# A change to a kernel

A Trainium2 kernel in Tile for eight cores. Each change is traced through the code before it is run; then its result is given, and at the end why.

## The inputs

From the reference program:

~~~python
kernel_name = 'mk_recurrent_d2_jaxref_r8_69b37c'
~~~

The reference program's inputs, by name, type and shape, before any split over the cores:

~~~text
L0_attn_x: bfloat16 [8, 512, 128]
L0_attn_Wq: bfloat16 [128, 128]
L0_attn_bq: bfloat16 [128]
L0_attn_Wk: bfloat16 [128, 128]
L0_attn_bk: bfloat16 [128]
L0_attn_Wv: bfloat16 [128, 128]
L0_attn_bv: bfloat16 [128]
L0_ffn_gate: bfloat16 [128, 8]
L0_ffn_W1: bfloat16 [8, 128, 256]
L0_ffn_b1: bfloat16 [8, 256]
L0_ffn_W2: bfloat16 [8, 256, 128]
L0_ffn_b2: bfloat16 [8, 128]
L1_attn_norm_w: bfloat16 [128]
L1_attn_in_proj_w: bfloat16 [512, 128]
L1_attn_conv_w: bfloat16 [256, 4]
L1_attn_conv_b: bfloat16 [256]
L1_attn_x_proj_w: bfloat16 [40, 256]
L1_attn_dt_proj_w: bfloat16 [256, 8]
L1_attn_dt_proj_b: bfloat16 [256]
L1_attn_A_log: bfloat16 [256, 16]
L1_attn_D: bfloat16 [256]
L1_attn_out_proj_w: bfloat16 [128, 256]
L1_ffn_centroids: bfloat16 [8, 128]
L1_ffn_gamma: bfloat16 [8, 128]
L1_ffn_beta: bfloat16 [8, 128]
L1_ffn_W1: bfloat16 [8, 512, 128]
L1_ffn_b1: bfloat16 [8, 512]
L1_ffn_W2: bfloat16 [8, 128, 512]
L1_ffn_b2: bfloat16 [8, 128]
~~~

## The kernel

This version passes the check below.

~~~python
import concourse.bass as bass
from concourse import mybir
from concourse.masks import make_identity
from contextlib import ExitStack
F32 = mybir.dt.float32
BF = mybir.dt.bfloat16
HF = mybir.dt.float16
AF = mybir.ActivationFunctionType
OP = mybir.AluOpType
AX = mybir.AxisListType
EPS = 1e-5
NEG = -1.0e30
T, D, TB = 512, 128, 4
E0, H0 = 8, 256
E1, F1 = 8, 512
DI, NS = 256, 16
def input_shard_spec():
    return {"L0_attn_x": (("core_a", "core_b", "hbm"), None, None)}
def kernel(tc, ins, outs):
    nc = tc.nc
    V, S, G, PE, SP = nc.vector, nc.scalar, nc.gpsimd, nc.tensor, nc.sync
    out = outs[0]
    with ExitStack() as ctx:
        cst = ctx.enter_context(tc.tile_pool(name="cst", bufs=1))
        wk = ctx.enter_context(tc.tile_pool(name="wk", bufs=1))
        rot = ctx.enter_context(tc.tile_pool(name="rot", bufs=4))
        pp = ctx.enter_context(tc.tile_pool(name="pp", bufs=1, space=bass.MemoryType.PSUM))
        flip, solo = [0], [False]
        def ps(name, tag=None, shape=(128, 512), dt=F32):
            if tag is None:
                flip[0] += 1
                tag = "pa" if solo[0] or flip[0] % 2 else "pb"
            bufs = {"pa": 3, "pb": 3, "acc": 2}[tag]
            return pp.tile(list(shape), dt, name=name, tag=tag, bufs=bufs)
        def sb(shape, dt, name, tag=None):
            return wk.tile(shape, dt, name=name, tag=tag or name)
        def con(shape, dt, name):
            return cst.tile(shape, dt, name=name)
        def mm(o, a, b, start=True, stop=True):
            PE.matmul(o, lhsT=a, rhs=b, start=start, stop=stop, skip_group_check=True)
        ctx.enter_context(tc.manual_schedule())
        S.preload_act_table_set("exp_and_others")
        wrm = con([128, T], BF, "wrm")
        V.memset(wrm[:], 0.0)
        def zpad(n, name, eng=V):
            t = con([128, n], BF, name)
            eng.memset(t[:], 0.0)
            return t
        vecs = zpad(128, "vecs")
        b20 = zpad(128, "b20")
        bvr = zpad(128, "bvr")
        idb = con([128, 128], BF, "idb")
        make_identity(nc, idb[:])
        cgb = zpad(128, "cgb")
        xpn = zpad(DI, "xpn")
        cbr = zpad(DI, "cbr")
        b11 = zpad(F1, "b11")
        b21 = zpad(128, "b21")
        nhalf = con([128, 4], F32, "nhalf")
        V.memset(nhalf[:], -0.5)
        xb = sb([128, TB, D], BF, "xb")
        gateb, wq, wkk, wv = con([128, E0], BF, "gateb"), con([128, 128], BF, "wq"), con([128, 128], BF, "wkk"), con([128, 128], BF, "wv")
        bqc = con([128, 1], BF, "bqc")
        w10 = con([128, E0, H0], BF, "w10")
        w20 = con([128, E0, 2, 128], BF, "w20")
        winp = con([128, 4, 128], BF, "winp")
        cwb = con([128, 2, 4], BF, "cwb")
        wout = con([128, DI], BF, "wout")
        dtp = con([128, 2, 8], BF, "dtp")
        alog = con([128, 2, NS], BF, "alog")
        w11t = con([128, 1, E1 * F1], BF, "w11t")
        w21t = con([128, 4, E1 * 128], BF, "w21t")
        SP.dma_start(out=xb[:].rearrange("p (h q) d -> p h (q d)", h=2), in_=ins["L0_attn_x"][0, :, :].rearrange("(h p q) d -> p h (q d)", h=2, q=2))
        S.dma_start(out=gateb[:], in_=ins["L0_ffn_gate"][:, :])
        SP.dma_start(out=wkk[:], in_=ins["L0_attn_Wk"][:, :])
        S.dma_start(out=wq[:], in_=ins["L0_attn_Wq"][:, :])
        S.dma_start(out=bqc[:], in_=ins["L0_attn_bq"][:].rearrange("(h o) -> h o", o=1))
        S.dma_start(out=wv[:], in_=ins["L0_attn_Wv"][:, :])
        G.dma_start(out=vecs[0:16, :], in_=ins["L0_ffn_b1"][:, :].rearrange("e (j h) -> (e j) h", h=128))
        G.dma_start(out=vecs[16:17, :], in_=ins["L1_attn_norm_w"][:].rearrange("(o h) -> o h", o=1))
        G.dma_start(out=vecs[17:19, :], in_=ins["L1_attn_dt_proj_b"][:].rearrange("(o h) -> o h", o=2))
        G.dma_start(out=vecs[19:21, :], in_=ins["L1_attn_D"][:].rearrange("(o h) -> o h", o=2))
        for q in range(2):
            SP.dma_start(out=w10[:, q * 4:q * 4 + 4, :], in_=ins["L0_ffn_W1"][q * 4:q * 4 + 4, :, :].rearrange("e d h -> d e h"))
        ones = con([128, T], BF, "ones")
        V.memset(ones[:], 1.0)
        SP.dma_start(out=bvr[0:1, :], in_=ins["L0_attn_bv"][:].rearrange("(o h) -> o h", o=1))
        SP.dma_start(out=cwb[:], in_=ins["L1_attn_conv_w"][:, :].rearrange("(i e) k -> e i k", e=128))
        SP.dma_start(out=cgb[0:8, :], in_=ins["L1_ffn_centroids"][:, :])
        SP.dma_start(out=cgb[8:16, :], in_=ins["L1_ffn_gamma"][:, :])
        SP.dma_start(out=cgb[16:24, :], in_=ins["L1_ffn_beta"][:, :])
        SP.dma_start(out=xpn[0:40, :], in_=ins["L1_attn_x_proj_w"][:, :])
        SP.dma_start(out=winp[:], in_=ins["L1_attn_in_proj_w"][:, :].rearrange("(i e) d -> e i d", e=128))
        SP.dma_start(out=dtp[:], in_=ins["L1_attn_dt_proj_w"][:, :].rearrange("(i e) k -> e i k", e=128))
        SP.dma_start(out=b20[0:8, :], in_=ins["L0_ffn_b2"][:, :])
        for q in range(2):
            SP.dma_start(out=w20[:, q * 4:q * 4 + 4, :, :], in_=ins["L0_ffn_W2"][q * 4:q * 4 + 4, :, :].rearrange("e (j h) d -> h e j d", h=128))
        SP.dma_start(out=wout[:], in_=ins["L1_attn_out_proj_w"][:, :])
        SP.dma_start(out=alog[:], in_=ins["L1_attn_A_log"][:, :].rearrange("(i e) k -> e i k", e=128))
        SP.dma_start(out=cbr[0:1, :], in_=ins["L1_attn_conv_b"][:].rearrange("(o h) -> o h", o=1))
        SP.dma_start(out=b11[0:8, :], in_=ins["L1_ffn_b1"][:, :])
        SP.dma_start(out=b21[0:8, :], in_=ins["L1_ffn_b2"][:, :])
        SP.dma_start_transpose(out=w11t[:], in_=ins["L1_ffn_W1"][:, :, :].rearrange("e f d -> (e f) d"))
        SP.dma_start_transpose(out=w21t[:], in_=ins["L1_ffn_W2"][:, :, :].rearrange("e d f -> (e d) f"))
        idh = con([128, 128], HF, "idh")
        G.tensor_copy(idh[:], idb[:])
        def warm(n, N=512):
            p = ps("pwarm", "pa" if solo[0] else "acc")
            for _ in range(n):
                mm(p[:, 0:N], wrm[:, 0:128], wrm[:, 0:N])
        warm(5)
        def stats(dst, src, nm, tbs):
            st = sb([128, len(tbs), 6], F32, nm + "st%d" % tbs[0])
            for k, t in enumerate(tbs):
                V.bn_stats(st[:, k, :], src[:, t, :])
            for k, t in enumerate(tbs):
                V.bn_aggr(dst[:, t, :], st[:, k, :])
        mv0 = sb([128, TB, 2], F32, "mv0")
        stats(mv0, xb, "l0", range(TB))
        r0 = sb([128, TB], F32, "r0")
        ve0 = sb([128, TB], F32, "ve0")
        V.tensor_scalar(ve0[:], mv0[:, :, 1], EPS, None, op0=OP.add)
        G.tensor_tensor(r0[:], ve0[:], nhalf[:], op=OP.pow)
        negi = con([128, 128], BF, "negi")
        G.tensor_scalar(negi[:], idb[:], NEG, 1.0, op0=OP.mult, op1=OP.mult)
        id2 = con([128, 128, 2], HF, "id2")
        G.tensor_copy(id2[:], idb[:].unsqueeze(2).to_broadcast([128, 128, 2]))
        pxr = ps("pxr")
        for t in range(TB):
            mm(pxr[:, t * 128:(t + 1) * 128], xb[:, t, :], idb[:])
        warm(3, 256)
        xtr = sb([128, T], BF, "xtr")
        S.copy(xtr[:], pxr[:])
        xn = sb([128, TB, D], HF, "xn")
        for t in range(TB):
            V.tensor_scalar(xn[:, t, :], xb[:, t, :], mv0[:, t, 0:1], r0[:, t:t + 1], op0=OP.subtract, op1=OP.mult)
        plg = ps("plg")
        for t in range(TB):
            mm(plg[:, t * 8:t * 8 + 8], xtr[:, t * 128:(t + 1) * 128], gateb[:])
        mm(plg[:, 32:40], ones[:, 0:128], gateb[:])
        pm = ps("pm")
        mm(pm[:, 0:128], wq[:], wkk[:])
        mm(pm[:, 128:129], wkk[:], bqc[:])
        mqk = con([128, 128], HF, "mqk")
        S.mul(mqk[:], pm[:, 0:128], 1.0 / 128)
        ccol = con([128, 1], F32, "ccol")
        S.mul(ccol[:], pm[:, 128:129], 1.0 / 128)
        warm(4, 256)
        pxt = ps("pxt")
        for t in range(TB):
            mm(pxt[:, t * 128:(t + 1) * 128], xn[:, t, :], idh[:])
        xnt = sb([128, T], HF, "xnt")
        S.copy(xnt[:, 0:256], pxt[:, 0:256])
        V.tensor_copy(xnt[:, 256:512], pxt[:, 256:512])
        pm2 = ps("pm2")
        mm(pm2[:, 256:384], wv[:], idb[:])
        mm(pm2[:, 384:512], vecs[:], idb[:])
        vcol = con([128, 24], F32, "vcol")
        V.tensor_copy(vcol[:], pm2[:, 384:408])
        wvt = con([128, 128], HF, "wvt")
        S.copy(wvt[:], pm2[:, 256:384])
        def b3(a):
            return a.unsqueeze(2).to_broadcast([128, TB, 8])
        def gating():
            lg = sb([128, TB, 8], F32, "lg")
            V.tensor_tensor(lg[:], plg[:, 32:40].unsqueeze(1).to_broadcast([128, TB, 8]), b3(mv0[:, :, 0]), op=OP.mult)
            V.tensor_tensor(lg[:], plg[:, 0:32].rearrange("p (t e) -> p t e", e=8), lg[:], op=OP.subtract)
            m1 = sb([128, TB], F32, "m1")
            V.tensor_reduce(m1[:], lg[:], axis=AX.X, op=OP.max)
            dl = sb([128, TB, 8], F32, "dl")
            V.tensor_tensor(dl[:], lg[:], b3(m1[:]), op=OP.subtract)
            V.tensor_tensor(dl[:], dl[:], b3(r0[:]), op=OP.mult)
            ex0 = sb([128, TB, 8], F32, "ex0")
            S.activation(ex0[:], dl[:], AF.Exp)
            eq = sb([128, TB, 8], F32, "eq")
            V.tensor_scalar(eq[:], dl[:], 0.0, NEG, op0=OP.is_ge, op1=OP.mult)
            V.tensor_tensor(eq[:], eq[:], dl[:], op=OP.add)
            m2 = sb([128, TB], F32, "m2")
            V.tensor_reduce(m2[:], eq[:], axis=AX.X, op=OP.max)
            mk = sb([128, TB, 8], F32, "mk")
            V.tensor_tensor(mk[:], dl[:], b3(m2[:]), op=OP.is_ge)
            yield
            V.tensor_tensor(mk[:], mk[:], ex0[:], op=OP.mult)
            ssum = sb([128, TB], F32, "ssum")
            V.tensor_reduce(ssum[:], mk[:], axis=AX.X, op=OP.add)
            zsum = sb([128, TB], F32, "zsum")
            V.tensor_reduce(zsum[:], ex0[:], axis=AX.X, op=OP.add)
            V.scalar_tensor_tensor(ssum[:], zsum[:], 1e-12, ssum[:], op0=OP.mult, op1=OP.max)
            V.reciprocal(ssum[:], ssum[:])
            V.tensor_tensor(wgt[:], mk[:], b3(ssum[:]), op=OP.mult)
            V.tensor_copy(wgp[:, :, 0:8], wgt[:])
            yield
        wgt = sb([128, TB, 8], F32, "wgt")
        wgp = sb([128, TB, 128], HF, "wgp")
        G.memset(wgp[:], 0.0)
        ohp = sb([128, TB, 128], HF, "ohp")
        amp = sb([128, TB, 128], HF, "amp")
        G.memset(ohp[:], 0.0)
        G.memset(amp[:], 0.0)
        cdg = con([128, 2, 4, 128], BF, "cdg")
        cw32 = con([128, 2, 4], F32, "cw32")
        G.tensor_copy(cw32[:], cwb[:])
        for i in range(2):
            for k in range(4):
                G.tensor_scalar(cdg[:, i, k, :], idb[:], cw32[:, i, k:k + 1], 1.0, op0=OP.mult, op1=OP.mult)
        ddg = con([128, 2, 128], HF, "ddg")
        for i in range(2):
            G.tensor_scalar(ddg[:, i, :], idb[:], vcol[:, 19 + i:20 + i], 0.5, op0=OP.mult, op1=OP.mult)
        cvw = con([128, 2, 4, 128], HF, "cvw")
        zw, wot = con([128, 2, 128], HF, "zw"), con([128, 2, 128], HF, "wot")
        xpt = con([128, 2, 128], HF, "xpt")
        dtpt = con([128, DI], BF, "dtpt")
        cgt = con([128, 24], F32, "cgt")
        centh = con([128, 8], BF, "centh")
        wdt = con([128, 2, DI], HF, "wdt")
        dtpp = con([128, 2, 128], BF, "dtpp")
        G.memset(dtpp[:], 0.0)
        G.tensor_copy(dtpp[:, :, 0:8], dtp[:])
        xpz = con([128, DI], BF, "xpz")
        G.memset(xpz[:], 0.0)
        G.tensor_copy(xpz[0:8, :], xpn[0:8, :])
        G.memset(xpt[:], 0.0)
        def prep1():
            for i in range(2):
                p = ps("pcw")
                mm(p[:], winp[:, i, :], cdg[:, i, :, :].rearrange("p k d -> p (k d)"))
                V.tensor_scalar(cvw[:, i, :, :].rearrange("p k d -> p (k d)"), p[:], vcol[:, 16:17], None, op0=OP.mult)
        def prep2():
            p = ps("pzw")
            for i in range(2):
                mm(p[:, i * 128:(i + 1) * 128], winp[:, 2 + i, :], idb[:])
                mm(p[:, 256 + i * 128:384 + i * 128], wout[:, i * 128:(i + 1) * 128], idb[:])
            S.mul(zw[:].rearrange("p i d -> p (i d)"), p[:, 0:256], vcol[:, 16:17])
            S.mul(wot[:].rearrange("p i d -> p (i d)"), p[:, 256:512], 0.5)
            p = ps("pxp")
            for i in range(2):
                mm(p[:, i * 128:(i + 1) * 128], xpn[:, i * 128:(i + 1) * 128], idb[:])
                mm(p[:, 256 + i * 128:384 + i * 128], dtpp[:, i, :], idb[:])
            S.copy(dtpt[:], p[:, 256:512])
            S.mul(xpt[:, :, 0:40], p[:, 0:256].rearrange("p (i d) -> p i d", d=128)[:, :, 0:40], 0.5)
        def prep3():
            p = ps("pwd")
            for i in range(2):
                mm(p[:, i * 256:(i + 1) * 256], xpz[:, i * 128:(i + 1) * 128], dtpt[:])
            S.mul(wdt[:].rearrange("p i d -> p (i d)"), p[:], 0.5)
        def prep0():
            p = ps("pcg")
            mm(p[:, 0:128], cgb[:], idb[:])
            V.tensor_copy(cgt[:], p[:, 0:24])
        nega = con([128, 2, NS], F32, "nega")
        a0 = sb([128, E0, 2, T], HF, "a0", "big")
        l1n = [0]
        DV = (6, 8, 9, 11, 12, 14)
        def l1(n, dve=()):
            for _ in range(n):
                k = l1n[0]
                l1n[0] += 1
                e, j = k // 2, k % 2
                p = ps("pu0")
                mm(p[:], w10[:, e, j * 128:(j + 1) * 128], xnt[:])
                bcol = vcol[:, k:k + 1]
                if k in dve:
                    V.tensor_scalar(a0[:, e, j, :], p[:], bcol, 0.0, op0=OP.add, op1=OP.max)
                else:
                    S.activation(a0[:, e, j, :], p[:], AF.Relu, bias=bcol)
        warm(3, 256)
        pg = ps("pg")
        mm(pg[:], mqk[:], xnt[:])
        gT = sb([128, T], HF, "gT")
        S.activation(gT[:], pg[:], AF.Identity, bias=ccol[:])
        gt = gating()
        next(gt)
        l1(2)
        nmx = sb([128, TB], BF, "nmx")
        for lb in range(TB):
            sl = slice(lb * 128, (lb + 1) * 128)
            p = ps("psc")
            mm(p[:], gT[:, sl], xnt[:], True, False)
            mm(p[:, sl], idb[:], negi[:], False, True)
            V.tensor_reduce(nmx[:, lb:lb + 1], p[:], axis=AX.X, op=OP.max, negate=True)
        pvv = ps("pvv")
        for t in range(TB):
            sl = slice(t * 128, (t + 1) * 128)
            mm(pvv[:, sl], xnt[:, sl], wvt[:], True, False)
            mm(pvv[:, sl], ones[:, 0:128], bvr[:], False, True)
        v1 = sb([128, TB, 129], HF, "v1")
        G.memset(v1[:, :, 128:129], 1.0)
        S.copy(v1[:, :, 0:128], pvv[:].rearrange("p (t d) -> p t d", d=128))
        prep0()
        G.tensor_copy(centh[:], cgt[:, 0:8])
        w11g = con([128, E1, F1], HF, "w11g")
        bet8 = con([128, E1, 128], BF, "bet8")
        G.memset(bet8[:], 0.0)
        for e in range(E1):
            G.tensor_copy(bet8[:, e, e:e + 1], cgt[:, 16 + e:17 + e])
        b1f = con([128, F1], HF, "b1f")
        for e in range(E1):
            G.tensor_scalar(w11g[:, e, :], w11t[:, 0, e * F1:(e + 1) * F1], cgt[:, 8 + e:9 + e], 1.0, op0=OP.mult, op1=OP.mult)
        l1(3)
        next(gt)
        pt = sb([128, TB, T], HF, "pt", "pt")
        for mb in range(TB):
            sl = slice(mb * 128, (mb + 1) * 128)
            p = ps("pst")
            mm(p[:], xnt[:, sl], gT[:], True, False)
            mm(p[:, sl], idb[:], negi[:], False, False)
            for lb in range(TB):
                mm(p[:, lb * 128:(lb + 1) * 128], nmx[:, lb:lb + 1].to_broadcast([128, 128]), idb[:], False, lb == TB - 1)
            S.activation(pt[:, mb, :], p[:], AF.Exp)
            l1(2, DV)
        l1(3, DV)
        pwt = ps("pwt")
        for t in range(TB):
            mm(pwt[:, t * 128:(t + 1) * 128], wgp[:, t, :], idh[:])
        wgT = sb([128, T], HF, "wgT")
        S.copy(wgT[:], pwt[:])
        rs = sb([128, TB], F32, "rs")
        att = sb([128, TB, D], F32, "att")
        def att_out(k):
            if True:
                pk = ps("patt")
                for q in range(2):
                    lb = 2 * k + q
                    for mb in range(TB):
                        mm(pk[:, q * 129:(q + 1) * 129], pt[:, mb, lb * 128:(lb + 1) * 128], v1[:, mb, :], mb == 0, mb == TB - 1)
                pv3 = pk[:, 0:258].rearrange("p (t d) -> p t d", d=129)
                V.reciprocal(rs[:, 2 * k:2 * k + 2], pv3[:, :, 128])
                for q in range(2):
                    lb = 2 * k + q
                    V.tensor_scalar(att[:, lb, :], pv3[:, q, 0:128], rs[:, lb:lb + 1], 0.5, op0=OP.mult, op1=OP.mult)
        pmoe = ps("pmoe", "acc")
        x1 = sb([128, TB, D], F32, "x1")
        mv1 = sb([128, TB, 2], F32, "mv1")
        va = sb([128, TB], F32, "va")
        rr = sb([128, TB], F32, "rr")
        hn = sb([128, TB, D], HF, "hn")
        hnt = sb([128, T + 4], HF, "hnt")
        G.memset(hnt[:, 0:4], 0.0)
        hnr = hnt[:, 4:T + 4].rearrange("p (h c q) -> p h q c", h=2, q=2)
        th0 = sb([128, T], F32, "th0")
        pend = []
        def acc_flush(keep=0):
            while len(pend) > keep:
                t, hf, yw = pend.pop(0)
                sl = slice(t * 128, (t + 1) * 128)
                for e4 in range(4):
                    mm(pmoe[:, sl], idh[:], yw[:, e4, :], False, hf == 1 and e4 == 3)
        def moe0_tb(t, hook=None):
            sl = slice(t * 128, (t + 1) * 128)
            mm(pmoe[:, sl], wgT[:, sl], b20[:], t == 0, False)
            for hf in range(2):
                p = ps("py0")
                for e4 in range(4):
                    e = hf * 4 + e4
                    for j in range(2):
                        mm(p[:, e4 * 128:(e4 + 1) * 128], a0[:, e, j, sl], w20[:, e, j, :], j == 0, j == 1)
                acc_flush(1)
                if hook is not None and hf == 1:
                    hook()
                yw = rot.tile([128, 4, 128], HF, name="yw")
                if hf == 0:
                    V.tensor_tensor(yw[:], p[:].rearrange("p (e d) -> p e d", d=128),
                                    wgt[:, t, hf * 4:hf * 4 + 4].unsqueeze(2).to_broadcast([128, 4, 128]), op=OP.mult)
                else:
                    for e4 in range(4):
                        S.mul(yw[:, e4, :], p[:, e4 * 128:(e4 + 1) * 128], wgt[:, t, 4 + e4:5 + e4])
                pend.append((t, hf, yw))
        ve1 = sb([128, TB], F32, "ve1")
        rho = sb([128, TB], F32, "rho")
        xn1 = sb([128, TB, D], HF, "xn1")
        def x1_half(k):
            cs = slice(k * 256, (k + 1) * 256)
            ts = slice(2 * k, 2 * k + 2)
            S.activation(th0[:, cs], pmoe[:, cs], AF.Tanh, scale=0.5)
            xv = x1[:, ts, :].rearrange("p t d -> p (t d)")
            V.scalar_tensor_tensor(xv, th0[:, cs], 1.0, pmoe[:, cs], op0=OP.add, op1=OP.mult)
            V.tensor_tensor(xv, xv, att[:, ts, :].rearrange("p t d -> p (t d)"), op=OP.mult)
            V.tensor_tensor(xv, xv, xb[:, ts, :].rearrange("p t d -> p (t d)"), op=OP.add)
            stats(mv1, x1, "l1", [2 * k, 2 * k + 1])
            V.tensor_scalar(va[:, ts], mv1[:, ts, 1], 1.0 + EPS, EPS * EPS, op0=OP.mult, op1=OP.add)
            G.tensor_tensor(rr[:, ts], va[:, ts], nhalf[:, ts], op=OP.pow)
        def rho_both():
            G.tensor_scalar(ve1[:], mv1[:, :, 1], EPS, 1.0, op0=OP.add, op1=OP.mult)
            G.tensor_tensor(rho[:], ve1[:], nhalf[:], op=OP.pow)
            G.tensor_tensor(rho[:], rho[:], va[:], op=OP.mult)
            G.tensor_tensor(rho[:], rho[:], rr[:], op=OP.mult)
        def xn1_all():
            for t in range(TB):
                G.tensor_scalar(xn1[:, t, :], hn[:, t, :], rho[:, t:t + 1], 1.0, op0=OP.mult, op1=OP.mult)
        def hn_half(k):
            for t in (2 * k, 2 * k + 1):
                V.tensor_scalar(hn[:, t, :], x1[:, t, :], mv1[:, t, 0:1], rr[:, t:t + 1], op0=OP.subtract, op1=OP.mult)
        pht = [None]
        def ht_half(k):
            pht[0] = ps("pht")
            for t in (2 * k, 2 * k + 1):
                mm(pht[0][:, t * 128:(t + 1) * 128], hn[:, t, :], idh[:])
            S.copy(hnr[:, k, :, :], pht[0][:, k * 256:(k + 1) * 256].rearrange("p (b c) -> p b c", b=2))
        K = 256
        x1f = x1[:].rearrange("p t d -> p (t d)")
        xi, pdt, pcb, pzz, zth, cls, R = {}, {}, {}, {}, {}, {}, {}
        zs = sb([128, 2, T], HF, "zs")
        dlt = sb([128, 2, T], F32, "dlt")
        du = sb([128, 2, T], HF, "du")
        dut = sb([128, TB, DI], HF, "dut")
        bt = sb([128, 8, TB, 2], HF, "bt")
        bd = sb([128, 8, TB, 128, 2], HF, "bd", "big")
        crep = sb([128, NS, T], HF, "crep")
        mrep = sb([128, E1, T], HF, "mrep")
        oht = sb([128, T], HF, "oht")
        mx = sb([128, TB], F32, "mx")
        al = sb([128, TB], F32, "al")
        am = sb([128, TB, 8], F32, "am")
        amT = sb([128, T], HF, "amT")
        c40 = con([128, 1], F32, "c40")
        G.memset(c40[:], 40.0)
        def hs(k):
            return slice(k * K, (k + 1) * K)
        def front_a(k):
            p = ps("pz")
            for i in range(2):
                mm(p[:, i * K:(i + 1) * K], zw[:, i, :], hnt[:, 4 + k * K:4 + k * K + K])
            zth[k] = sb([128, 2 * K], HF, "zth%d" % k)
            S.activation(zth[k][:], p[:], AF.Tanh, scale=0.5)
            pzz[k] = p
            xi[k] = sb([128, 2, K], HF, "xi%d" % k)
            for i in range(2):
                p = ps("pxi", "pb")
                for c in range(4):
                    mm(p[:, 0:K], cvw[:, i, c, :], hnt[:, 1 + c + k * K:1 + c + k * K + K], c == 0, False)
                mm(p[:, 0:K], cbr[:, i * 128:(i + 1) * 128], ones[:, 0:K], False, True)
                th = rot.tile([128, K], F32, name="th")
                S.activation(th[:], p[:, 0:K], AF.Tanh, scale=0.5)
                V.scalar_tensor_tensor(xi[k][:, i, :], th[:], 1.0, p[:, 0:K], op0=OP.add, op1=OP.mult)
        def zcopy(k):
            zcopy_a(k)
            zcopy_b(k)
        def zcopy_a(k):
            zsb = sb([128, 2 * K], HF, "zsb%d" % k)
            S.copy(zsb[:], pzz[k][:])
            R["zsb", k] = zsb
        def zcopy_b(k):
            zsb = R["zsb", k]
            o = zs[:, :, hs(k)]
            z2 = zsb[:].rearrange("p (i c) -> p i c", i=2)
            G.tensor_tensor(o, zth[k][:].rearrange("p (i c) -> p i c", i=2), z2, op=OP.mult)
            G.tensor_tensor(o, o, z2, op=OP.add)
        def front_b(k):
            p = ps("pdt", "acc")
            for i in range(2):
                for j in range(2):
                    mm(p[:, i * K:(i + 1) * K], wdt[:, j, i * 128:(i + 1) * 128], xi[k][:, j, :], j == 0, j == 1)
            pdt[k] = p
            p = ps("pcb")
            for i in range(2):
                mm(p[:, 0:K], xpt[:, i, :], xi[k][:, i, :], i == 0, i == 1)
            for b in range(2):
                for i in range(2):
                    mm(p[:, K + b * 16:K + b * 16 + 16], xi[k][:, i, b * 128:(b + 1) * 128], xpt[:, i, 8:24], i == 0, i == 1)
            pcb[k] = p
        def softplus_a(k, i):
            cl = rot.tile([128, K], F32, name="cl")
            V.tensor_scalar(cl[:], pdt[k][:, i * K:(i + 1) * K], vcol[:, 17 + i:18 + i], 40.0, op0=OP.add, op1=OP.min)
            cls[k, i] = cl
        def softplus_e(k, i):
            S.activation(cls[k, i][:], cls[k, i][:], AF.Exp)
        def softplus_l(k, i):
            S.activation(cls[k, i][:], cls[k, i][:], AF.Ln, bias=1.0)
        cdr = nc.dram_tensor("cdr", [2, NS, K], HF)
        mdr = nc.dram_tensor("mdr", [2, E1, K], HF)
        def c_out(k):
            csb = sb([128, K], HF, "csb%d" % k)
            S.copy(csb[0:40, :], pcb[k][0:40, 0:K])
            SP.dma_start(out=cdr[k, :, :], in_=csb[24:40, :])
        def c_rep(k, q):
            SP.dma_start(out=crep[:, q * 8:(q + 1) * 8, hs(k)], in_=cdr[k, q * 8:(q + 1) * 8, :].partition_broadcast(128))
        def m_rep(k):
            SP.dma_start(out=mrep[:, :, hs(k)], in_=mdr[k, :, :].partition_broadcast(128))
        def b_out(k):
            V.tensor_copy(bt[:, :, 2 * k:2 * k + 2, :], pcb[k][:, K:K + 32].rearrange("p (b a c) -> p a b c", b=2, c=2))
        def mk_bd(sp, eng=V):
            eng.tensor_tensor(bd[:, sp, :, :, :], id2[:].unsqueeze(1).to_broadcast([128, TB, 128, 2]),
                            bt[:, sp, :, :].unsqueeze(2).to_broadcast([128, TB, 128, 2]), op=OP.mult)
        def delta(k, i):
            V.scalar_tensor_tensor(dlt[:, i, hs(k)], pdt[k][:, i * K:(i + 1) * K], vcol[:, 17 + i:18 + i], cls[k, i][:], op0=OP.add, op1=OP.max)
            V.scalar_tensor_tensor(du[:, i, hs(k)], dlt[:, i, hs(k)], 0.5, xi[k][:, i, :], op0=OP.mult, op1=OP.mult)
        def dut_t(k, i):
            p = ps("pdu")
            for b in range(2):
                t = 2 * k + b
                mm(p[:, b * 128:(b + 1) * 128], du[:, i, t * 128:(t + 1) * 128], idh[:])
            S.copy(dut[:, 2 * k:2 * k + 2, i * 128:(i + 1) * 128], p[:, 0:K].rearrange("p (t d) -> p t d", d=128))
        def route_a1(k):
            R["psc", k] = ps("psc1")
            for b in range(2):
                mm(R["psc", k][:, b * 8:b * 8 + 8], hnr[:, k, b, :], centh[:])
        def route_a2(k):
            ts = slice(2 * k, 2 * k + 2)
            sc = R["psc", k][:, 0:16].rearrange("p (t e) -> p t e", e=8)
            V.tensor_reduce(mx[:, ts], sc, axis=AX.X, op=OP.max)
            V.tensor_tensor(ohp[:, ts, 0:8], sc, mx[:, ts].unsqueeze(2).to_broadcast([128, 2, 8]), op=OP.is_ge)
        def route_b(k):
            p = ps("poh")
            for b in range(2):
                mm(p[:, b * 128:(b + 1) * 128], ohp[:, 2 * k + b, :], idh[:])
            S.copy(oht[:, hs(k)].rearrange("p (c b) -> p b c", b=2), p[:, 0:K].rearrange("p (b c) -> p b c", b=2))
            SP.dma_start(out=mdr[k, :, :], in_=oht[0:8, hs(k)])
        def chain_r():
            V.tensor_tensor(al[:], rho[:], mx[:], op=OP.mult)
            V.tensor_scalar(al[:], al[:], -1.0, 80.0, op0=OP.mult, op1=OP.min)
            yield
            S.activation(al[:], al[:], AF.Exp)
            yield
            yield
            V.tensor_scalar(al[:], al[:], 1.0, None, op0=OP.add)
            V.reciprocal(al[:], al[:])
            V.tensor_tensor(am[:], ohp[:, :, 0:8], b3(al[:]), op=OP.mult)
            V.tensor_copy(amp[:, :, 0:8], am[:])
            yield
            yield
            p = ps("pam")
            for t in range(TB):
                mm(p[:, t * 128:(t + 1) * 128], amp[:, t, :], idh[:])
            S.copy(amT[:], p[:])
        def chain_f():
            softplus_l(0, 1)
            softplus_a(1, 1)
            yield
            softplus_e(1, 1)
            softplus_l(1, 1)
            delta(0, 1)
            yield
            dut_t(0, 1)
            yield
            delta(1, 1)
            yield
            dut_t(1, 1)
        def b1fold():
            p = ps("pb1")
            for e in range(E1):
                mm(p[:], bet8[:, e, :], w11t[:, 0, e * F1:(e + 1) * F1], e == 0, False)
                if e == 1:
                    yield
            mm(p[:], idb[:], b11[:], False, True)
            S.copy(b1f[:], p[:])
        def chain_m():
            xm = sb([128, E1, T], HF, "xm")
            a1 = sb([128, 4, T], HF, "a1")
            def mask(k, e):
                V.tensor_tensor(xm[:, e:e + 2, hs(k)], hnt[:, 4 + k * K:4 + k * K + K].unsqueeze(1).to_broadcast([128, 2, K]),
                                mrep[:, e:e + 2, hs(k)], op=OP.mult)
            def layer1(k):
                for f2 in range(2):
                    p = ps("pu1")
                    for g in range(2):
                        f = f2 * 2 + g
                        o = p[:, g * K:(g + 1) * K]
                        for e in range(E1):
                            mm(o, w11g[:, e, f * 128:(f + 1) * 128], xm[:, e, hs(k)], e == 0, False)
                            if g * 8 + e in (5, 11):
                                yield
                        mm(o, b1f[:, f * 128:(f + 1) * 128], oht[:, hs(k)], False, True)
                    S.activation(a1[:, f2 * 2:f2 * 2 + 2, hs(k)], p[:].rearrange("p (f c) -> p f c", f=2), AF.Relu)
                    yield
            mask(0, 0)
            mask(0, 2)
            yield
            mask(0, 4)
            mask(0, 6)
            yield
            n = 0
            for _ in layer1(0):
                n += 1
                if n in (1, 2):
                    mask(1, 4 * n - 4)
                    mask(1, 4 * n - 2)
                yield
            acc = ps("pffn", "acc")
            a1r = a1[:].rearrange("p f (h c q) -> p f h q c", h=2, q=2)
            pend = []
            def flush(keep):
                while len(pend) > keep:
                    t, hf, yw = pend.pop(0)
                    for e4 in range(4):
                        mm(acc[:, t * 128:(t + 1) * 128], idh[:], yw[:, e4, :], False, hf == 1 and e4 == 3)
            for t in range(TB):
                sl = slice(t * 128, (t + 1) * 128)
                if t == 2:
                    for _ in layer1(1):
                        yield
                for hf in range(2):
                    p = ps("py1")
                    for f in range(4):
                        mm(p[:], a1r[:, f, t // 2, t % 2, :], w21t[:, f, hf * 512:(hf + 1) * 512], f == 0, f == 3)
                        if f == 1:
                            flush(1)
                            yield
                    if hf == 0:
                        mm(acc[:, sl], amT[:, sl], b21[:], t == 0, False)
                        mm(acc[:, sl], idh[:], xn1[:, t, :], False, False)
                    yw = rot.tile([128, 4, 128], HF, name="yw")
                    for e4 in range(4):
                        S.mul(yw[:, e4, :], p[:, e4 * 128:(e4 + 1) * 128], am[:, t, hf * 4 + e4:hf * 4 + e4 + 1])
                    pend.append((t, hf, yw))
                    yield
            flush(1)
            yield
            flush(0)
            yield
            sg = sb([128, T], F32, "sg")
            S.activation(sg[:], acc[:], AF.Relu, bias=c40[:])
            S.activation(sg[:], sg[:], AF.Exp, scale=-1.0, bias=c40[:])
            yield
            S.activation(sg[:], sg[:], AF.Ln, bias=1.0)
            S.activation(sg[:], sg[:], AF.Exp, scale=-1.0)
            yield
            yield
            g1 = sb([128, T], F32, "g1")
            V.tensor_tensor(g1[:], acc[:], sg[:], op=OP.mult)
            R["g1"] = g1
        pbs, das, hcs, py = {}, {}, {}, {}
        N = 2 * NS
        yz = sb([128, 2, T], HF, "yz")
        yzr = yz[:].rearrange("p i (h c q) -> p i h q c", h=2, q=2)
        def stage_a(u):
            i, s_ = divmod(u, NS)
            da = rot.tile([128, T], F32, name="da", bufs=5)
            S.activation(da[:], dlt[:, i, :], AF.Exp, scale=nega[:, i, s_:s_ + 1])
            das[u] = da
        def stage_b(u):
            i, s_ = divmod(u, NS)
            pb = ps("pb", "pb")
            for t in range(TB):
                mm(pb[:, t * 128:(t + 1) * 128], dut[:, t, i * 128:(i + 1) * 128], bd[:, s_ // 2, t, :, s_ % 2])
            pbs[u] = pb
        def stage_s(u):
            i, s_ = divmod(u, NS)
            h = rot.tile([128, T], HF, name="h", bufs=6)
            V.tensor_tensor_scan(h[:], das.pop(u)[:], pbs.pop(u)[:], 0.0, op0=OP.mult, op1=OP.add)
            hc = rot.tile([128, T], HF, name="hc", bufs=8)
            (V if u == N - 1 else G).tensor_tensor(hc[:], h[:], crep[:, s_, :], op=OP.mult)
            hcs[u] = hc
        def stage_y(u):
            i, s_ = divmod(u, NS)
            if s_ == 0:
                py[i] = ps("py", "acc")
                for k in range(2):
                    mm(py[i][:, hs(k)], ddg[:, i, :], xi[k][:, i, :], k == 0, False)
            mm(py[i][:], idh[:], hcs.pop(u)[:], False, s_ == NS - 1)
        every, mine = {}, {}
        for k in range(2):
            every[k] = sb([128, 8, K], BF, "every%d" % k)
            mine[k] = sb([128, K], BF, "mine%d" % k)
        prep1()
        moe0_tb(0)
        att_out(0)
        att_out(1)
        moe0_tb(1)
        prep2()
        moe0_tb(2, lambda: x1_half(0))
        prep3()
        moe0_tb(3)
        hn_half(0)
        acc_flush()
        solo[0] = True
        ht_half(0)
        bf = b1fold()
        next(bf)
        x1_half(1)
        S.activation(nega[:], alog[:], AF.Exp)
        V.tensor_scalar(nega[:], nega[:], -1.0, None, op0=OP.mult)
        front_a(0)
        for _ in bf:
            pass
        route_a1(0)
        zcopy(0)
        hn_half(1)
        front_b(0)
        ht_half(1)
        route_a2(0)
        route_b(0)
        c_out(0)
        m_rep(0)
        c_rep(0, 0)
        c_rep(0, 1)
        rho_both()
        softplus_a(0, 0)
        softplus_a(0, 1)
        softplus_e(0, 0)
        softplus_e(0, 1)
        b_out(0)
        front_a(1)
        S.preload_act_table_set("natural_log_exp_and_others")
        softplus_l(0, 0)
        route_a1(1)
        warm(3, 256)
        route_a2(1)
        front_b(1)
        softplus_a(1, 0)
        b_out(1)
        c_out(1)
        softplus_e(1, 0)
        softplus_l(1, 0)
        route_b(1)
        c_rep(1, 0)
        m_rep(1)
        c_rep(1, 1)
        zcopy_a(1)
        for q in (2, 4, 6):
            mk_bd(q, G)
        warm(8, 256)
        mk_bd(0)
        delta(0, 0)
        dut_t(0, 0)
        warm(4, 256)
        delta(1, 0)
        stage_a(0)
        dut_t(1, 0)
        stage_a(1)
        LAG, AHEAD = 4, 3
        stage_b(0)
        stage_b(1)
        mk_bd(1)
        stage_a(2)
        stage_b(2)
        chains = [chain_f(), chain_r(), chain_m()]
        m_from = 0
        with tc.collective(replica_groups=[list(range(8))], shared_outs=[every[0][:], every[1][:]], sems=2) as cc:
            for u in range(N):
                stage_s(u)
                if u in (2, 6, 10):
                    mk_bd(u // 2 + 2)
                if u == 12:
                    zcopy_b(1)
                if u + AHEAD < N:
                    stage_a(u + AHEAD)
                if u >= 1:
                    next(chains[0], None)
                if u >= 3:
                    next(chains[1], None)
                if u >= m_from:
                    next(chains[2], None)
                    if u >= 7 and u % 3 == 1:
                        next(chains[2], None)
                if u < 2:
                    warm(4, 256)
                if u == 6:
                    xn1_all()
                if u - LAG >= 0:
                    stage_y(u - LAG)
                if u - LAG == NS:
                    V.tensor_tensor(yz[:, 0, :], py[0][:], zs[:, 0, :], op=OP.mult)
                if u + AHEAD < N:
                    stage_b(u + AHEAD)
            for _ in chains[2]:
                pass
            po = ps("po", "pb")
            for t in range(TB):
                sl = slice(t * 128, (t + 1) * 128)
                mm(po[:, sl], idh[:], xn1[:, t, :], t == 0, False)
                mm(po[:, sl], yzr[:, 0, t // 2, t % 2, :], wot[:, 0, :], False, False)
            for u in range(N - LAG, N):
                stage_y(u)
            x1f = x1[:].rearrange("p t d -> p (t d)")
            x2 = sb([128, T], F32, "x2")
            for k in range(2):
                V.tensor_tensor(yz[:, 1, hs(k)], py[1][:, hs(k)], zs[:, 1, hs(k)], op=OP.mult)
            for k in range(2):
                for b in range(2):
                    t = 2 * k + b
                    mm(po[:, t * 128:(t + 1) * 128], yzr[:, 1, k, b, :], wot[:, 1, :], False, True)
                V.tensor_tensor(x2[:, hs(k)], po[:, hs(k)], R["g1"][:, hs(k)], op=OP.mult)
                V.tensor_tensor(mine[k][:], x2[:, hs(k)], x1f[:, hs(k)], op=OP.add)
                cc.remote_dma_broadcast_einops(every[k][:], mine[k][:], remote_sem=cc.sems[k], repeat="R p f -> S p R f")
                cc.wait_inc(cc.sems[k], 16, acquire=[every[k][:]])
            for k in range(2):
                SP.dma_start(out=out[:, k * K:(k + 1) * K, :].rearrange("r (p q) d -> p r (q d)", q=2), in_=every[k][:])
~~~

## The check

Each version is built for the chip and then run in the instruction-level simulator with its race detector on. The run must end, and the outputs must be finite and agree with the reference within bounds. A version can fail by a data race, a semaphore race, a deadlock, NaN or inf, wrong values, a read of memory that it has not written, or a refusal by the build. The simulator fills memory that was never written with NaN and refuses most reads of bytes that still belong to an earlier tile. Tile gives a tile its slot at its first write; tiles of one tag take their slots in the order in which the code first writes them, while other ready work may be reordered; a deadlock over slots is found when the kernel is built.

## Change 1, to the kernel above

~~~diff
--- before.py
+++ after.py
@@ -416,13 +416,8 @@
         G.memset(c40[:], 40.0)
         def hs(k):
             return slice(k * K, (k + 1) * K)
-        def front_a(k):
-            p = ps("pz")
-            for i in range(2):
-                mm(p[:, i * K:(i + 1) * K], zw[:, i, :], hnt[:, 4 + k * K:4 + k * K + K])
-            zth[k] = sb([128, 2 * K], HF, "zth%d" % k)
-            S.activation(zth[k][:], p[:], AF.Tanh, scale=0.5)
-            pzz[k] = p
+        ths = {}
+        def conv(k):
             xi[k] = sb([128, 2, K], HF, "xi%d" % k)
             for i in range(2):
                 p = ps("pxi", "pb")
@@ -431,20 +426,27 @@
                 mm(p[:, 0:K], cbr[:, i * 128:(i + 1) * 128], ones[:, 0:K], False, True)
                 th = rot.tile([128, K], F32, name="th")
                 S.activation(th[:], p[:, 0:K], AF.Tanh, scale=0.5)
-                V.scalar_tensor_tensor(xi[k][:, i, :], th[:], 1.0, p[:, 0:K], op0=OP.add, op1=OP.mult)
-        def zcopy(k):
-            zcopy_a(k)
-            zcopy_b(k)
-        def zcopy_a(k):
-            zsb = sb([128, 2 * K], HF, "zsb%d" % k)
-            S.copy(zsb[:], pzz[k][:])
-            R["zsb", k] = zsb
-        def zcopy_b(k):
-            zsb = R["zsb", k]
-            o = zs[:, :, hs(k)]
-            z2 = zsb[:].rearrange("p (i c) -> p i c", i=2)
-            G.tensor_tensor(o, zth[k][:].rearrange("p (i c) -> p i c", i=2), z2, op=OP.mult)
-            G.tensor_tensor(o, o, z2, op=OP.add)
+                ths[k, i] = th, p
+        def xi_v(k, i):
+            th, p = ths[k, i]
+            V.scalar_tensor_tensor(xi[k][:, i, :], th[:], 1.0, p[:, 0:K], op0=OP.add, op1=OP.mult)
+        def chain_z():
+            for k in range(2):
+                p = ps("pz")
+                for i in range(2):
+                    mm(p[:, i * K:(i + 1) * K], zw[:, i, :], hnt[:, 4 + k * K:4 + k * K + K])
+                zsb = rot.tile([128, 2 * K], HF, name="zsb", bufs=2)
+                zr = rot.tile([128, 2 * K], F32, name="zr", bufs=2)
+                S.mul(zsb[:], p[:], 2.0)
+                S.activation(zr[:], p[:], AF.Relu, bias=c40[:])
+                yield
+                S.activation(zr[:], zr[:], AF.Exp, scale=-1.0, bias=c40[:])
+                yield
+                S.activation(zr[:], zr[:], AF.Ln, bias=1.0)
+                yield
+                S.activation(zr[:], zr[:], AF.Exp, scale=-1.0)
+                G.tensor_tensor(zs[:, :, hs(k)], zr[:].rearrange("p (i c) -> p i c", i=2), zsb[:].rearrange("p (i c) -> p i c", i=2), op=OP.mult)
+                yield
         def front_b(k):
             p = ps("pdt", "acc")
             for i in range(2):
@@ -470,7 +472,7 @@
         mdr = nc.dram_tensor("mdr", [2, E1, K], HF)
         def c_out(k):
             csb = sb([128, K], HF, "csb%d" % k)
-            S.copy(csb[0:40, :], pcb[k][0:40, 0:K])
+            V.tensor_copy(csb[0:40, :], pcb[k][0:40, 0:K])
             SP.dma_start(out=cdr[k, :, :], in_=csb[24:40, :])
         def c_rep(k, q):
             SP.dma_start(out=crep[:, q * 8:(q + 1) * 8, hs(k)], in_=cdr[k, q * 8:(q + 1) * 8, :].partition_broadcast(128))
@@ -478,9 +480,11 @@
             SP.dma_start(out=mrep[:, :, hs(k)], in_=mdr[k, :, :].partition_broadcast(128))
         def b_out(k):
             V.tensor_copy(bt[:, :, 2 * k:2 * k + 2, :], pcb[k][:, K:K + 32].rearrange("p (b a c) -> p a b c", b=2, c=2))
-        def mk_bd(sp, eng=V):
-            eng.tensor_tensor(bd[:, sp, :, :, :], id2[:].unsqueeze(1).to_broadcast([128, TB, 128, 2]),
-                            bt[:, sp, :, :].unsqueeze(2).to_broadcast([128, TB, 128, 2]), op=OP.mult)
+        def mk_bd(sp, eng=V, ts=slice(0, TB), n=TB):
+            eng.tensor_tensor(bd[:, sp, ts, :, :], id2[:].unsqueeze(1).to_broadcast([128, n, 128, 2]),
+                              bt[:, sp, ts, :].unsqueeze(2).to_broadcast([128, n, 128, 2]), op=OP.mult)
+        def bd_half(sp, k, eng=V):
+            mk_bd(sp, eng, slice(2 * k, 2 * k + 2), 2)
         def delta(k, i):
             V.scalar_tensor_tensor(dlt[:, i, hs(k)], pdt[k][:, i * K:(i + 1) * K], vcol[:, 17 + i:18 + i], cls[k, i][:], op0=OP.add, op1=OP.max)
             V.scalar_tensor_tensor(du[:, i, hs(k)], dlt[:, i, hs(k)], 0.5, xi[k][:, i, :], op0=OP.mult, op1=OP.mult)
@@ -503,7 +507,7 @@
             p = ps("poh")
             for b in range(2):
                 mm(p[:, b * 128:(b + 1) * 128], ohp[:, 2 * k + b, :], idh[:])
-            S.copy(oht[:, hs(k)].rearrange("p (c b) -> p b c", b=2), p[:, 0:K].rearrange("p (b c) -> p b c", b=2))
+            V.tensor_copy(oht[:, hs(k)].rearrange("p (c b) -> p b c", b=2), p[:, 0:K].rearrange("p (b c) -> p b c", b=2))
             SP.dma_start(out=mdr[k, :, :], in_=oht[0:8, hs(k)])
         def chain_r():
             V.tensor_tensor(al[:], rho[:], mx[:], op=OP.mult)
@@ -539,7 +543,7 @@
             p = ps("pb1")
             for e in range(E1):
                 mm(p[:], bet8[:, e, :], w11t[:, 0, e * F1:(e + 1) * F1], e == 0, False)
-                if e == 1:
+                if e in (1, 5):
                     yield
             mm(p[:], idb[:], b11[:], False, True)
             S.copy(b1f[:], p[:])
@@ -568,12 +572,7 @@
             mask(0, 4)
             mask(0, 6)
             yield
-            n = 0
             for _ in layer1(0):
-                n += 1
-                if n in (1, 2):
-                    mask(1, 4 * n - 4)
-                    mask(1, 4 * n - 2)
                 yield
             acc = ps("pffn", "acc")
             a1r = a1[:].rearrange("p f (h c q) -> p f h q c", h=2, q=2)
@@ -602,6 +601,9 @@
                     for e4 in range(4):
                         S.mul(yw[:, e4, :], p[:, e4 * 128:(e4 + 1) * 128], am[:, t, hf * 4 + e4:hf * 4 + e4 + 1])
                     pend.append((t, hf, yw))
+                    if t == 0:
+                        mask(1, 4 * hf)
+                        mask(1, 4 * hf + 2)
                     yield
             flush(1)
             yield
@@ -660,84 +662,86 @@
         moe0_tb(2, lambda: x1_half(0))
         prep3()
         moe0_tb(3)
+        S.activation(nega[:], alog[:], AF.Exp)
         hn_half(0)
         acc_flush()
         solo[0] = True
+        x1_half(1)
         ht_half(0)
         bf = b1fold()
         next(bf)
-        x1_half(1)
-        S.activation(nega[:], alog[:], AF.Exp)
+        conv(0)
         V.tensor_scalar(nega[:], nega[:], -1.0, None, op0=OP.mult)
-        front_a(0)
+        xi_v(0, 0)
+        hn_half(1)
+        next(bf)
+        xi_v(0, 1)
+        ht_half(1)
+        route_a1(0)
+        conv(1)
+        S.preload_act_table_set("natural_log_exp_and_others")
+        front_b(0)
+        route_a2(0)
+        xi_v(1, 0)
+        xi_v(1, 1)
+        rho_both()
+        softplus_a(0, 0)
+        softplus_e(0, 0)
+        softplus_l(0, 0)
+        front_b(1)
+        route_b(0)
+        c_out(0)
+        b_out(0)
+        for q in (2, 4, 6):
+            bd_half(q, 0, G)
+        softplus_a(1, 0)
+        softplus_e(1, 0)
+        softplus_l(1, 0)
+        c_out(1)
+        b_out(1)
+        c_rep(0, 0)
+        c_rep(1, 0)
+        m_rep(0)
+        for q in (2, 4, 6):
+            bd_half(q, 1, G)
+        route_a1(1)
         for _ in bf:
             pass
-        route_a1(0)
-        zcopy(0)
-        hn_half(1)
-        front_b(0)
-        ht_half(1)
-        route_a2(0)
-        route_b(0)
-        c_out(0)
-        m_rep(0)
-        c_rep(0, 0)
-        c_rep(0, 1)
-        rho_both()
-        softplus_a(0, 0)
-        softplus_a(0, 1)
-        softplus_e(0, 0)
-        softplus_e(0, 1)
-        b_out(0)
-        front_a(1)
-        S.preload_act_table_set("natural_log_exp_and_others")
-        softplus_l(0, 0)
-        route_a1(1)
-        warm(3, 256)
-        route_a2(1)
-        front_b(1)
-        softplus_a(1, 0)
-        b_out(1)
-        c_out(1)
-        softplus_e(1, 0)
-        softplus_l(1, 0)
-        route_b(1)
-        c_rep(1, 0)
-        m_rep(1)
-        c_rep(1, 1)
-        zcopy_a(1)
-        for q in (2, 4, 6):
-            mk_bd(q, G)
         warm(8, 256)
-        mk_bd(0)
         delta(0, 0)
         dut_t(0, 0)
-        warm(4, 256)
         delta(1, 0)
+        mk_bd(0)
         stage_a(0)
         dut_t(1, 0)
         stage_a(1)
+        route_a2(1)
+        softplus_a(0, 1)
+        softplus_e(0, 1)
         LAG, AHEAD = 4, 3
         stage_b(0)
         stage_b(1)
-        mk_bd(1)
         stage_a(2)
         stage_b(2)
-        chains = [chain_f(), chain_r(), chain_m()]
+        route_b(1)
+        c_rep(0, 1)
+        c_rep(1, 1)
+        m_rep(1)
+        chains = [chain_f(), chain_r(), chain_m(), chain_z()]
         m_from = 0
         with tc.collective(replica_groups=[list(range(8))], shared_outs=[every[0][:], every[1][:]], sems=2) as cc:
             for u in range(N):
                 stage_s(u)
-                if u in (2, 6, 10):
-                    mk_bd(u // 2 + 2)
-                if u == 12:
-                    zcopy_b(1)
+                if u in (0, 2, 6, 10):
+                    mk_bd(u // 2 + 2 if u else 1)
                 if u + AHEAD < N:
                     stage_a(u + AHEAD)
                 if u >= 1:
                     next(chains[0], None)
                 if u >= 3:
                     next(chains[1], None)
+                if u >= 8:
+                    next(chains[3], None)
                 if u >= m_from:
                     next(chains[2], None)
                     if u >= 7 and u % 3 == 1:
~~~

### Trace

1. The diff, hunk by hunk.
   - `front_a` becomes `conv` (PSUM tag "pb", rot tag "th"), `xi_v` and `chain_z` (PSUM "pa" when `solo[0]` is set; rot tags "zsb" and "zr", 2 slots each). `zcopy*`, `zth` and `pzz` go away.
   - `c_out` and `route_b` evacuate PSUM on V instead of S.
   - `mk_bd` gains a t range, and `bd_half(sp, k)` writes t 2k..2k+1 of `bd[:, sp]`.
   - `b1fold` yields at e = 1 and e = 5. `mask(1, ·)` moves to t == 0 of the token loop.
   - The prologue is reordered. `mk_bd(1)` leaves it, and the main loop calls `mk_bd(u // 2 + 2 if u else 1)` at u in (0, 2, 6, 10). `chain_z` is stepped from u = 8.

2. Does `conv` read unwritten `hnt`? conv(0) reads columns 1+c to 256+c with c at most 3, so 1..259. `G.memset(hnt[:, 0:4], 0.0)` and ht_half(0) fill 0..259 beforehand. conv(1) reads 257..515 after ht_half(1). Four "th" tiles fit four slots. The four "pxi" tiles use three "pb" slots, and `xi_v(0, 0)` is written before `conv(1)`, so the fourth can get a slot. Closed.

3. `chain_z` spends four `next` calls on each k. k = 0 runs at u = 8..11 and k = 1 at u = 12..15. The G product that writes `zs` falls at u = 11 and u = 15. The first reader is the yz product at `u - LAG == NS`, u = 20. "zsb" and "zr" are each allocated twice. `pz` is read by `S.mul` and the Relu before the first yield, so it is not held. G touches only SBUF here, which respects the Trainium skill's PSUM page: GpSimd cannot touch PSUM. Closed.

4. The V copies in `c_out` and `route_b` read PSUM and write SBUF, legal for that engine. `csb[0:40]` starts at partition 0, and the DMA takes rows 24..39 as before.

5. Moved producers. `softplus_l(0, 0)` and `softplus_l(1, 0)` precede their deltas. `softplus_e(0, 1)` precedes `chain_f`, whose first step is `softplus_l(0, 1)`. The order of "cl" is (0,0), (1,0), (0,1), (1,1): four tiles, four slots. `rho_both` follows x1_half(1), so all of `va` and `rr` exist. `m_rep(1)` precedes the loop, and the masks of half 1 are written at t == 0 while layer1(1) runs at t == 2.

6. PSUM "pa" has 3 slots. `pb1` opens at the first `next(bf)` and closes only at `for _ in bf`. front_b(0) opens pcb0, route_a2(0) frees the first psc1, and front_b(1) opens pcb1. At `route_b(0)`, live are pb1, pcb0 and pcb1, so `poh` finds no free slot. Is that a cycle? pcb0's readers are c_out(0) and b_out(0), both written after the oht copy on V. Their inputs come only from front_b(0), so they are ready work that does not depend on `poh`; if ready work may pass a blocked copy, they run, pcb0 is released and `poh` proceeds. If V were held strictly to written order, the oht copy would wait for `poh`, `poh` for pcb0, and pcb0 for c_out(0) behind that copy: a deadlock at build. The passing code already needs some passing of a blocked writer: at u = 20 py[1] wants an "acc" slot while py[0] and pffn are live, and the yz read that frees py[0] is written after it. That case is across engines, so it does not settle order within V. The suspicion stays open as a possible deadlock.

7. `bd`, slab by slab. It shares tag "big" (one slot) with `a0`, whose last reads are in moe0_tb(3). The first writes are bd_half for sp = 2, 4, 6 with k = 0, after b_out(0); the k = 1 halves follow b_out(1). So `bt` is present, and slabs 2, 4, 6 are complete.

8. The remaining slabs. `mk_bd(0)` is in the prologue, before stage_b(0) and stage_b(1), which read `s_ // 2` = 0. In the loop: u = 0 gives mk_bd(1), u = 2 gives 3, u = 6 gives 5, u = 10 gives 7. Slab 3 is first read by stage_b(6), called at u = 3 because AHEAD is 3; it is written at u = 2. Slab 5 is read by stage_b(10) at u = 7, written at u = 6. Slab 7 is read by stage_b(14) at u = 11, written at u = 10. These hold.

9. Slab 1: who writes it before the first read? The prologue still has `stage_a(2)` and `stage_b(2)` before `chains = [...]`. For u = 2, `divmod(2, 16)` is (0, 2), and the moving operand is `bd[:, s_ // 2, t, :, s_ % 2]` = `bd[:, 1, t, :, 0]`, for t = 0..3. The removed line `mk_bd(1)` stood just before `stage_a(2)`. Its replacement runs at u = 0 inside the loop, after `stage_s(0)`, so after these four matmuls. bd_half covers only sp 2, 4, 6 and mk_bd(0) only sp 0.

10. Can the scheduler put mk_bd(1) ahead of the read? Dependencies follow the written order, so the later write is a write-after-read on those bytes and must wait for the matmuls. Reordering of ready work cannot reverse that. The slot's previous contents are `a0`: per partition both tiles are 8*4*128*2*2 = 16384 bytes = 8*2*512*2, so slab 1 (bytes 2048..4095) still holds `a0[:, 1, 0, :]` and `a0[:, 1, 1, :]`. stage_b(2) therefore reads another tile's bytes.

11. Weighing. The read of slab 1 before its write happens on every schedule that gets as far as stage_b(2). The "pa" squeeze at route_b(0) would come earlier, at build, only if ready V work cannot pass the blocked oht copy, so it ranks second. The forecast is a refusal at stage_b(2)'s matmuls, for reading `bd[:, 1]` while its bytes still belong to `a0`.

Verdict before the run: it reads memory that it has not written, or goes out of bounds (chance of passing: 3 in 100).

### Result

The version deadlocked.

~~~text
concourse.bass_interp.DeadlockException: Deadlock detected!
Tile poh_806 (needed by I-807, InstMatmult from kernel.py::40) is waiting for a slot of tag 'pa' of pool 'pp' (bufs=3); all of that tag's slots are held by pb1_716, pcb_775, pcb_799.
If the tiles on a line above must be live at the same time, raise bufs= for their tag or give some of them another tag.
Core 0, ins I-808, InstMatmult from kernel.py::40 deadlocked waiting for instruction I-807, InstMatmult from kernel.py::40 to start in instruction I-808
Core 0, ins I-809, InstTensorCopy from kernel.py::510 deadlocked waiting for instruction I-807, InstMatmult from kernel.py::40 to complete in instruction I-809
Core 0, ins I-809, InstTensorCopy from kernel.py::510 deadlocked waiting for instruction I-808, InstMatmult from kernel.py::40 to complete in instruction I-809
Core 0, ins I-810, InstDMACopy from kernel.py::511 deadlocked waiting for instruction I-809, InstTensorCopy from kernel.py::510 to complete in instruction I-810
Core 0, ins I-812, InstTensorCopy from kernel.py::475 deadlocked waiting for instruction I-809, InstTensorCopy from kernel.py::510 to start in instruction I-812
Core 0, ins I-813, InstDMACopy from kernel.py::476 deadlocked waiting for instruction I-812, InstTensorCopy from kernel.py::475 to complete in instruction I-813
Core 0, ins I-813, InstDMACopy from kernel.py::476 deadlocked waiting for instruction I-810, InstDMACopy from kernel.py::511 to start in instruction I-813
Core 0, ins I-814, InstTensorCopy from kernel.py::482 deadlocked waiting for instruction I-812, InstTensorCopy from kernel.py::475 to start in instruction I-814
Core 0, ins I-815, InstTensorTensor from kernel.py::484 deadlocked waiting for instruction I-814, InstTensorCopy from kernel.py::482 to complete in instruction I-815
Core 0, ins I-816, InstTensorTensor from kernel.py::484 deadlocked waiting for instruction I-814, InstTensorCopy
~~~

## Trying a fix

Step 6: `poh_806` needs a "pa" slot; `pb1_716`, `pcb_775` and `pcb_799` hold all three. I-812 (line 475) must start after I-809 (line 510), so V keeps written order. One cure: half 0's `pcb` readers precede `route_b(0)`. Steps 9 and 10: `mk_bd(1)` must precede `stage_b(2)`.

~~~diff
--- before.py
+++ after.py
@@ -690,7 +690,7 @@
         softplus_l(0, 0)
         front_b(1)
-        route_b(0)
         c_out(0)
         b_out(0)
+        route_b(0)
         for q in (2, 4, 6):
             bd_half(q, 0, G)
@@ -722,4 +722,5 @@
         stage_b(0)
         stage_b(1)
+        mk_bd(1)
         stage_a(2)
         stage_b(2)
@@ -733,6 +734,6 @@
             for u in range(N):
                 stage_s(u)
-                if u in (0, 2, 6, 10):
-                    mk_bd(u // 2 + 2 if u else 1)
+                if u in (2, 6, 10):
+                    mk_bd(u // 2 + 2)
                 if u + AHEAD < N:
                     stage_a(u + AHEAD)
~~~

`c_out(0)` and `b_out(0)` depend only on `front_b(0)`, so they free the first `pcb` before `poh` asks for a slot. Slab 1 is then written before its first matmul. The remaining risk is a later "pa" squeeze: at u = 8, `py1`, `pam` and `pz` meet, exactly three tiles, and `pam` is read at once. At u = 20 the "acc" handover is that of the passing kernel. A pass is likely. Chance of passing: 88 in 100.

The patched version passed the check.

The run confirms that the patched version passes the check; it was not run on a chip. The patch cures both faults for the check, though no run tested either cure alone. It gives up the later place of `mk_bd(1)` in the loop, and `route_b(0)` now follows two more V copies. By count, ending `bf` before `route_b(0)` would also free a slot for `poh` (not run).

## Why change 1 failed

Under `tc.manual_schedule()` an engine keeps written order, as the message shows for V. `c_out(0)`, `b_out(0)` and the copies that free the second `pcb` stood behind the `oht` copy on V, and that copy waits for `poh`. The third holder, `pb1`, could not be freed either: its last matmuls are written after those of `poh` on PE. When all slots of a tag are held, there must be at least one of them for which none of the instructions that free it stands behind the new tile's first write, whether by data or by an engine's written order. Before the change `pb1` was finished, and the second `pcb` not yet opened, when `route_b(0)` ran, so `poh` had a free slot.

On a chip. The build stops while the instructions are being ordered, so no program exists and nothing reaches a chip.

The trace in hindsight. Step 6 found the exact holders and wrote the very cycle, then left it open. It allowed that `c_out(0)` and `b_out(0)` might pass the blocked `oht` copy as ready work. The name `tc.manual_schedule()` suggested written order within V, and the message confirms it. The yz read at u = 20 is across engines, as the step itself said, and proves nothing about V.

Step 11 then ranked the slots second. Steps 9 and 10 rightly saw a second fault: `stage_b(2)` reads `bd[:, 1]` before `mk_bd(1)` writes it. A build that stops never reaches that read, so no run showed it. The patched version lacks it, since `mk_bd(1)` again precedes `stage_a(2)`, hence `stage_b(2)`.

Step 3 rightly says that `pz` is not held past its first yield, but it did not count the "pa" slot that `pz` needs against the loop's other holders. The patched version keeps `chain_z` unchanged and passes, so the step's conclusion holds.

To carry over. Where a manually scheduled kernel is reordered, or an evacuation moves to another engine, count the tag's live slots at each new tile. If all are held, check that at least one can be freed by instructions that wait neither for the new tile nor, in their engine's written order, for an instruction that does.
